# A change to a kernel

A Trainium2 kernel in raw Bass. Each change is traced through the code before it is run; then its result is given, and at the end why.

## The inputs

From the reference program:

~~~python
kernel_name = 'mk_flamingo_gated_d1_seqx_r8_16f9f3'
~~~

The reference program's inputs, by name, type and shape:

~~~text
x: float32 [8, 128, 512]
ctx_4096: float32 [8, 128, 512]
mask_BxSxS2_bk0: bool [8, 128, 128]
g_xattn: float32 [1]
g_ffn: float32 [1]
L0_xattn_position_bias: float32 [32, 128, 128]
L0_xattn_ln_weight: float32 [512]
L0_xattn_w_q: float32 [4096, 512]
L0_xattn_w_k: float32 [4096, 512]
L0_xattn_w_v: float32 [4096, 512]
L0_xattn_w_out: float32 [512, 4096]
L0_ffn_weight: float32 [512, 512]
L0_ffn_weight_scale: float32 [1]
L0_ffn_bias: float32 [512]
~~~

## The kernel

This version passes the check below. Parts that the changes do not touch are left out, as marked.

~~~python
from contextlib import ExitStack
import concourse.bass as bass
from concourse import mybir
ALU = mybir.AluOpType
ACT = mybir.ActivationFunctionType
F32 = mybir.dt.float32
F32R = mybir.dt.float32r
BF16 = mybir.dt.bfloat16
U8 = mybir.dt.uint8
P = 128
BANKS = 8
EPS = 1e-5
# ... lines 13 to 16 left out
class Part:
    def __init__(self, steps, first_step, first_split):
# ... lines 19 to 21 left out
        self.index = {step: n for n, step in enumerate(steps)}
        self.splits = [sum(s[0] not in UNSPLIT for s in steps[:n + 1]) for n in range(len(steps))]
    def bank(self, step):
        return (self.first_step + self.index[step]) % BANKS
    def done(self, step, i=0):
        return self.first_step + self.index[step] + 1 + i * len(self.steps)
    def split(self, step, i=0):
        return self.first_split + self.splits[self.index[step]] + i * self.splits[-1]
    def fillable(self, step, *operands, i=0):
        n = max([self.index[step] - BANKS + 1] + [self.index[s] + 1 for s in operands])
        return max(self.first_step + n, 0) + i * len(self.steps)
def flamingo_layer(nc, x, ctx_rows, mask, g_xattn, g_ffn, pos_bias, ln_weight, w_q, w_k, w_v, w_out,
                   w_ffn, w_ffn_scale, ffn_bias, out):
    B, L, D = x.shape
    HD = w_q.shape[0]
    H = HD // P
    C = D // P
    PAIRS = H // 2
    LOOPS = PAIRS - 2
    HB = B // 2
    assert L == P and D == 4 * P and HB * P == 512
# ... lines 43 to 58 stand in the diff
        ("V", j) for j in range(B // 2)]
    PROJECTIONS = ([("Q", 0, 0), ("Q", 0, 1)] + quarters("A", 0) + quarters("S", 0)
                   + [("Q", 1, 0), ("Q", 1, 1)] + quarters("A", 1)
                   + quarters("S", 1) + [("V", j) for j in range(B // 2)])
    BODY = PROJECTIONS + [("O", b) for b in range(B)]
    TAIL = [("LO", b) for b in range(6)] + [("YT", 0), ("LO", 6), ("LO", 7)]
    for b in range(1, B):
        TAIL += [("YT", b), ("F", b - 1)]
    TAIL += [("F", B - 1)]
    EPILOGUE = (PROJECTIONS[:12] + [("TF", j) for j in range(C)] + PROJECTIONS[12:]
# ... lines 69 to 74 left out
    assert len(ENTRY) % BANKS == 0 and len(BODY) % BANKS == 0 and len(BODY_UNITS) % 2 == 0
# ... lines 76 to 84 left out
    with ExitStack() as stack:
        def sb(name, shape, dtype):
            return stack.enter_context(nc.sbuf_tensor(name, shape, dtype))
        def sem(name):
            return stack.enter_context(nc.semaphore(name))
        banks = [stack.enter_context(nc.psum_tensor(f"bank{k}", [P, 512], F32)) for k in range(BANKS)]
        def halves(name, shape):
            whole = sb(name, [P, 2] + shape[1:], F32R)
            return whole[:, 0], whole[:, 1]
        ctxT = halves("ctxT", [P, C, B * P])
        wqT = halves("wqT", [P, C, P])
        wvT = halves("wvT", [P, C, 2 * P])
# ... lines 97 to 104 stand in the diff
        xT_whole, attnT_whole, v_whole, pT_whole, woT_whole, qT_whole, attn_sum, attn_part, kT, scores_area = layout(
            ("xT", [P, 2, C, B * P], F32R), ("attnT", [P, 2, 2, B * P], F32R), ("v", [P, 2, B, 2 * P], F32R),
            ("pT", [P, 2, B, P], F32R), ("woT", [P, 2, 2, D], F32R), ("qT", [P, 2, B * P], F32R),
            ("attn_sum", [P, 4, 2, P], F32), ("attn_part", [P, 2, 2, P], F32),
            ("kT", [P, 2, 2, B * P], F32R), ("scores_area", [P, 4, 512], F32))
        _, last_rows, _, kept_area, _ = layout(
            ("rows_pad", [P, 2 * 8192 + 4096], F32), ("last_rows", [P, 4, D], F32), ("sum_pad", [P, 1536], F32),
            ("kept_area", [P, 2, 2, B * P], F32), ("scores_pad", [P, 2048], F32))
        sb("overlaid", [P, 2 * 8192 + 4096 + 2048 + 1536 + 4096 + 2048], F32)
        xT, attnT, v, pT, woT, qT, tT, kw = [
            (t[:, 0], t[:, 1]) for t in (xT_whole, attnT_whole, v_whole, pT_whole, woT_whole, qT_whole, tT_whole, kw_whole)]
        last_attnT = (kT[:, :, 0, :], kT[:, :, 1, :])
        woT_of_last = tuple(t.rearrange("p c n -> p (c n)").rearrange("p (s d) -> p s d", s=2) for t in wvT)
        wfT = tuple(t[:, :, 0:D] for t in xT)
        acc = sb("acc", [P, B, D], F32)
        raw = sb("raw", [P, 6, D], F32)
        rows = sb("rows", [P, 2, D], F32)
        blocked = rows
# ... lines 123 to 127 left out
        weight_f32 = sb("weight_f32", [P, 2, C, P], F32)
        probs = scores_area[:, 0:2, :].rearrange("p a (b k) -> p (a b) k", k=P)
        biases = scores_area[:, 2:4, :].rearrange("p a (b k) -> p (a b) k", k=P)
        u3, u4, p1, u2 = [gathered[:, n, :] for n in range(4)]
        ctx_tile = [ctx_area[:, b, :] for b in range(B)]
# ... lines 133 to 135 left out
        y_tile = [rows[:, 0, :], rows[:, 1, :]] + [scores_area[:, n, :] for n in range(4)]
# ... lines 137 to 151 left out
        var_eps = sb("var_eps", [P, B], F32)
        eps_col = sb("eps_col", [P, 1], F32)
        std = sb("std", [P, B], F32)
        rstd = sb("rstd", [P, B], F32)
        sqrt_dummy = sb("sqrt_dummy", [P, 1], F32)
        hvar = sb("hvar", [P, B], F32)
        rms = sb("rms", [P, B], F32)
        rrms = sb("rrms", [P, B], F32)
        shift = sb("shift", [P, B], F32)
        neg_mean = sb("neg_mean", [P, B], F32)
# ... lines 162 to 171 stand in the diff
        kw_ready = {name: sem(f"kw_ready_{name}") for name in ("A1", "S21", "S3", "A22S4")}
        product_done = [None] + [sem(f"product{n}_done") for n in range(1, 8)]
        p1_copied = sem("p1_copied")
        u2_made = sem("u2_made")
        u3_made = sem("u3_made")
        u4_made = sem("u4_made")
        key_blocks = ("C11", "C12", "C21", "C22")
        block_ready = {name: sem(f"ready_{name}") for name in key_blocks}
        block_stored = {name: sem(f"stored_{name}") for name in key_blocks}
# ... lines 181 to 184 left out
        ctx_landed = [sem(f"ctx_landed{b}") for b in range(B)]
# ... lines 186 to 228 left out
        ln_rows_ready = sem("ln_rows_ready")
# ... lines 230 to 246 left out
        def target(part, step):
            kind, n = step[0], step[1]
            bank = banks[part.bank(step)][:, :]
            four = bank.rearrange("p (c n) -> p c n", c=C)
            if kind == "TF":
                return [t[:, :, n * P:(n + 1) * P] for t in wfT] + [four]
            if kind == "PT":
                return [t[:, n * HB:(n + 1) * HB, :] for t in pT] + [four]
            if kind == "V":
                return [t[:, 2 * n:2 * n + 2, :] for t in v] + [bank.rearrange("p (b n) -> p b n", b=2)]
# ... lines 257 to 273 stand in the diff
                return kw_sets[:, u % 2, whole.index(name), :, :]
            return kw_sums[:, ("S3", "S2", "S1").index(name), :, :]
        def key_weight_group(group, u):
            if group == "A1":
                flat, at = kw_sets[:, u % 2, 0:2, :, :], slice(0, 2)
            elif group == "S21":
                flat, at = kw_sums[:, 1:3, :, :], slice(2, 4)
            elif group == "S3":
                flat, at = kw_sums[:, 0:1, :, :], slice(4, 5)
            else:
                flat, at = kw_sets[:, u % 2, 3:5, :, :], slice(5, 7)
            return [t.rearrange("p w c n -> p (w c n)") for t in (flat, kw[0][:, at], kw[1][:, at])]
        def product_bank(product, u):
            return banks[(len(PRODUCTS) * u + PRODUCTS.index(product)) % 6][:, :]
        def key_half(s, half):
            at = slice(half * 512, (half + 1) * 512)
            return kept_area[:, s, 1, at], kT[:, s, 0, at], kT[:, s, 1, at]
        def weight_unit(units, unit):
            kind, s, _ = unit
            flat = weight_f32[:, (units.first_step + units.index[unit]) % 2, :, :]
# ... lines 294 to 299 left out
        def y_target(b):
            return [t[:, :, b * P:(b + 1) * P] for t in ctxT] + [
                banks[tail.bank(("YT", b))][:, :].rearrange("p (c n) -> p c n", c=C)]
        def blocks(part, step):
            bank = banks[part.bank(step)][:, :].rearrange("p (b t n) -> p b t n", b=2, t=2)
# ... lines 305 to 309 left out
        def pT_halves(half):
            return [pT_f32[:, half, :].rearrange("p (b n) -> p b n", b=HB)] + [
                t[:, half * HB:(half + 1) * HB, :] for t in pT]
        block = stack.enter_context(nc.Block())
        @block.sync
        def _(sp):
# ... lines 316 to 318 left out
            def load_q(pair):
                load_blocks(raw_q.rearrange("p c (k a) -> p c k a", a=32), lambda g: wq_blocks[pair, g], wq_landed)
            def load_k(pair):
                load_blocks(raw_k.rearrange("p c (k a) -> p c k a", a=32), lambda g: wk_blocks[pair, g], wk_landed)
            def load_v(pair):
                load_blocks(raw_v.rearrange("p c (k a) -> p c k a", a=32), lambda g: wv_blocks[pair, g], wv_landed)
            def load_o(pair):
                for s in range(2):
                    load_blocks(raw_o[:, s, :].rearrange("p (k a) -> p k a", a=32),
                                lambda g: wo_blocks[pair, g, :, s], wo_landed)
            def load_ctx(b):
                sp.dma_start(ctx_tile[b], ctx_rows[b]).then_inc(ctx_landed[b], 16)
            def load_keys(pair, s):
                sp.dma_start(kept_area[:, s, 1, :], keys[2 * pair + s]).then_inc(keys_landed[s], 16)
            def store_block(name, u):
                s, half = int(name[1]) - 1, int(name[2]) - 1
# ... lines 335 to 346 stand in the diff
                sp.dma_start(acc[:, 2 * j:2 * j + 2, :],
                             x[2 * j:2 * j + 2].rearrange("b p d -> p b d")).then_inc(x_landed[j], 16)
            sp.wait_ge(kw_turned, 4)
            load_k(2)
            sp.dma_start(ln_row, ln_weight.partition_broadcast(P)).then_inc(ln_landed, 16)
            sp.dma_start(mask_u8[:, :, :], mask.rearrange("b q k -> q b k")).then_inc(mask_landed, 16)
            sp.dma_start(pos[:, :, :], pos_pairs[0]).then_inc(pos_landed, 16)
            sp.dma_start(gates[:, 0:1], g_xattn.partition_broadcast(P)).then_inc(gates_landed, 16)
            sp.dma_start(gates[:, 1:2], g_ffn.partition_broadcast(P)).then_inc(gates_landed, 16)
# ... lines 356 to 379 left out
            def load_pos(pair):
                sp.wait_ge(bias_ready, 2 * pair)
                sp.dma_start(pos[:, :, :], pos_pairs[pair]).then_inc(pos_landed, 16)
            def transpose_blocks(pair, s):
                head = 2 * pair + s
# ... lines 385 to 424 left out
            sp.wait_ge(bank_full, epi.done(("TF", C - 1)))
# ... lines 426 to 437 left out
        def _(pool):
# ... lines 439 to 452 left out
            def normalize_probs(head, halves=(0, 1)):
                for half in halves:
                    pool.wait_ge(recips_ready, 2 * head + half + 1)
                    part = probs[:, half * HB:(half + 1) * HB, :]
                    factor = recips[:, half * HB:(half + 1) * HB].unsqueeze(2).to_broadcast([P, HB, P])
                    nc.gpsimd.tensor_tensor(part, part, factor, ALU.mult).then_inc(probs_ready, 1)
            def weight_lo(units, unit, i=0):
                _, flat, hi, lo = weight_unit(units, unit)
                pool.wait_ge(w_hi_ready, units.done(unit, i))
                nc.gpsimd.tensor_tensor(lo, flat, hi.bitcast(F32), ALU.subtract).then_inc(w_ready, 1)
            def attention_lo(step, head):
                hi, lo = attn_slot(step)
                j = step[2]
                pool.wait_ge(attn_hi_ready, 4 * head + j + 1)
                nc.gpsimd.tensor_tensor(lo, attn_sum[:, j, :, :], hi.bitcast(F32),
                                        ALU.subtract).then_inc(attn_ready, 1)
            def transposed_probs_lo(head, half):
# ... lines 470 to 488 stand in the diff
                if name == "S1":
                    pool.wait_ge(kw_turned, 2 * u + 2)
                if u >= 1 and name in ("S1", "S3"):
                    pool.wait_ge(kw_ready["S21" if name == "S1" else "S3"], u)
                if u >= 2 and name == "S4":
                    pool.wait_ge(kw_ready["A22S4"], u - 1)
                if name in ("S2", "S4"):
                    pool.wait_ge(sums_made, 4 * u + (1 if name == "S2" else 2))
                nc.gpsimd.tensor_tensor(key_weights(name, u), key_weights(one, u), key_weights(other, u),
                                        op).then_inc(sums_made, 1)
            def key_weights_lo(group, u):
                flat, hi, lo = key_weight_group(group, u)
                pool.wait_ge(kw_hi[group], u + 1)
                nc.gpsimd.tensor_tensor(lo, flat, hi.bitcast(F32), ALU.subtract).then_inc(kw_ready[group], 1)
            def keys_lo_of(s, pair):
                for half in range(2):
# ... lines 505 to 516 stand in the diff
                    for name in ("S1", "S2", "S3", "S4"):
                        sum_key_weights(name, u + 1)
                    for group in ("A1", "S21", "S3"):
                        key_weights_lo(group, u + 1)
                if u == UNITS - 2:
                    weight_lo(entry_units, ("TQ", 0, 0))
                    keys_lo_of(0, 0)
            weight_lo(entry_units, ("TV", 0, 0))
            pool.wait_ge(mask_ready, 1)
            pool.wait_ge(u3_made, UNITS)
# ... lines 527 to 591 left out
            nc.gpsimd.tensor_tensor(bias_row, bias_row,
                                    tanhs[:, 1:2].to_broadcast([P, D]), ALU.mult).then_inc(gated_bias_ready, 1)
# ... lines 594 to 599 left out
        def _(act):
# ... lines 601 to 603 left out
            def split_hi(part, step, i=0):
                hi, _, bank = target(part, step)
                act.wait_ge(bank_full, part.done(step, i))
                nc.scalar.activation(hi, bank, ACT.Copy).then_inc(hi_ready, 1)
            def weight_hi(units, unit, last_use=None, i=0):
                _, flat, hi, _ = weight_unit(units, unit)
# ... lines 610 to 612 left out
                nc.scalar.activation(hi, flat, ACT.Copy).then_inc(w_hi_ready, 1)
            def attention_part(part, step, i=0):
# ... lines 615 to 618 left out
                nc.scalar.activation(attn_part[:, j % 2, :, :], blocks(part, step)[1],
                                     ACT.Copy).then_inc(attn_part_ready, 1)
            def attention_hi(part, step, i=0):
                act.wait_ge(evacuated, part.done(step, i))
                nc.scalar.activation(attn_slot(step)[0], attn_sum[:, step[2], :, :],
                                     ACT.Copy).then_inc(attn_hi_ready, 1)
# ... lines 625 to 637 left out
            def transposed_probs_hi(head, half, last_read):
                whole, hi, _ = pT_halves(half)
# ... lines 640 to 642 left out
                nc.scalar.activation(hi, whole, ACT.Copy).then_inc(pT_hi_ready, 1)
            def exps(head, halves=(0, 1)):
                for half in halves:
                    act.wait_ge(max_ready, 2 * head + half + 1)
                    for b in range(half * HB, (half + 1) * HB):
# ... lines 648 to 654 left out
            def turn_hi(turn):
                hi, _, bank = turn_target(turn)
                act.wait_ge(turned, turn_index[turn] + 1)
                nc.scalar.activation(hi, bank, ACT.Copy).then_inc(turned_hi, 1)
            def key_weights_hi(group, u):
                flat, hi, _ = key_weight_group(group, u)
                act.wait_ge(*{"A1": (kw_turned, 2 * u + 1), "S21": (sums_made, 4 * u + 2),
                              "S3": (sums_made, 4 * u + 3), "A22S4": (sums_made, 4 * u + 4)}[group])
                if u >= 1:
                    act.wait_ge(product_done[{"A1": 2, "S21": 5, "S3": 7, "A22S4": 3}[group]], u)
                nc.scalar.activation(hi, flat, ACT.Copy).then_inc(kw_hi[group], 1)
            def copy_p1(u):
                act.wait_ge(product_done[1], u + 1)
                if u >= 1:
                    act.wait_ge(u2_made, u)
                nc.scalar.activation(p1, product_bank(1, u), ACT.Copy).then_inc(p1_copied, 1)
            def keys_hi(s, pair):
                for half in range(2):
# ... lines 673 to 686 stand in the diff
                    act.wait_ge(var_ready, 1)
                    nc.scalar.activation(std[:, :], var_eps[:, :], ACT.Sqrt).then_inc(std_ready, 1)
                if u == 4:
                    act.wait_ge(var_ready, 2)
                    nc.scalar.activation(rms[:, :], hvar[:, :], ACT.Sqrt).then_inc(std_ready, 1)
                if 4 <= u < 4 + B:
                    normalize_x(u - 4)
                if u + 1 < UNITS:
                    key_weights_hi("S21", u + 1)
                if 5 <= u < 5 + B:
                    turn_hi(("XT", u - 5))
                if u + 1 < UNITS:
                    key_weights_hi("S3", u + 1)
                    key_weights_hi("A22S4", u + 1)
# ... lines 701 to 766 left out
            for j in range(C):
                hi, _, bank = target(epi, ("TF", j))
                act.wait_ge(bank_full, epi.done(("TF", j)))
                nc.scalar.activation(hi, bank, ACT.Copy, scale=scale_col[:, 0:1]).then_inc(hi_ready, 1)
# ... lines 771 to 782 left out
            def gate_acc(b):
                act.wait_ge(evacuated, epi.done(("O", b)))
                nc.scalar.activation(acc[:, b, :], acc[:, b, :], ACT.Copy,
# ... lines 786 to 793 left out
            def tail_std(b):
# ... lines 795 to 797 left out
                nc.scalar.activation(neg_mean[:, b:b + 1], mean_var[:, b, 0:1], ACT.Copy,
                                     scale=-1.0).then_inc(mean_negated, 1)
            def tail_rows(b):
                act.wait_ge(norm_ready, b + 1)
                act.wait_ge(mean_negated, b + 1)
                nc.scalar.activation(shift[:, b:b + 1], neg_mean[:, b:b + 1], ACT.Copy,
# ... lines 804 to 809 left out
            def split_y_hi(b):
                hi, _, bank = y_target(b)
                act.wait_ge(bank_full, tail.done(("YT", b)))
                nc.scalar.activation(hi, bank, ACT.Copy).then_inc(y_hi_ready, 1)
# ... lines 814 to 826 left out
        def _(pe):
            def transpose_chunks(bank, tile_of, n=C):
                for c in range(n):
                    last = nc.tensor.transpose(bank[:, c * P:(c + 1) * P], tile_of(c), ident[:, :])
                return last
# ... lines 832 to 839 left out
            def both(pair, pick):
                return [pick(t) for t in pair]
            def project(part, step, i, *operands):
                half = step[2]
                pe.wait_ge(evacuated, part.fillable(step, *operands, i=i))
                products(banks[part.bank(step)][:, :],
                         [(both(wqT, lambda t: t[:, c, :]),
                           both(xT, lambda t: t[:, c, half * 512:(half + 1) * 512]))
                          for c in range(C)]).then_inc(bank_full, 1)
            def values(part, j, i, *operands):
                step = ("V", j)
                pe.wait_ge(evacuated, part.fillable(step, *operands, i=i))
                for b in (2 * j, 2 * j + 1):
                    last = products(banks[part.bank(step)][:, (b % 2) * 2 * P:(b % 2 + 1) * 2 * P],
                                    [(both(ctxT, lambda t: t[:, c, b * P:(b + 1) * P]),
                                      both(wvT, lambda t: t[:, c, :])) for c in range(C)])
# ... lines 856 to 859 left out
            def scores(part, s, j, pair, i=0):
                step = ("S", s, j)
                pe.wait_ge(evacuated, part.fillable(step, ("Q", s, j // 2), i=i))
                pe.wait_ge(k_ready, 4 * pair + 2 * s + j // 2 + 1)
                for b in (2 * j, 2 * j + 1):
                    last = two_pass(banks[part.bank(step)][:, (b % 2) * 2 * P:(b % 2 + 1) * 2 * P],
# ... lines 866 to 868 left out
            def attend(part, step, head, i=0):
# ... lines 870 to 876 left out
                for b in (2 * j, 2 * j + 1):
                    last = two_pass(banks[part.bank(step)][:, (b % 2) * 2 * P:(b % 2 + 1) * 2 * P],
                                    both(v, lambda t: t[:, b, s * P:(s + 1) * P]),
                                    pT_whole[:, :, b, :])
                last.then_inc(bank_full, 1)
            def project_out(part, step, attn, wo, i=0):
                b = step[1]
                pe.wait_ge(evacuated, part.fillable(step, i=i))
                products(banks[part.bank(step)][:, :],
                         [(both(attn, lambda t: t[:, s, b * P:(b + 1) * P]),
# ... lines 887 to 905 stand in the diff
                        3: ("S4", ctxT, ctx_quarter(1, 1)), 4: ("A22", tT, lambda t, c: t[:, 3, c, :]),
                        5: ("S1", tT, lambda t, c: t[:, 1, c, :]), 6: ("S2", tT, lambda t, c: t[:, 0, c, :]),
                        7: ("S3", tT, lambda t, c: t[:, 2, c, :])}
            def multiply(product, u):
                group, used, value = {1: ("A1", block_ready["C11"], u), 2: ("A1", u2_made, u),
                                      6: ("S21", block_ready["C22"], u), 5: ("S21", u3_made, u),
                                      7: ("S3", block_ready["C21"], u), 4: ("A22S4", block_ready["C12"], u),
                                      3: ("A22S4", p1_copied, u + 1)}[product]
                pe.wait_ge(kw_ready[group], u + 1)
                if value >= 1:
                    pe.wait_ge(used, value)
                name, rows_T, quarter = OPERANDS[product]
                w = KEY_WEIGHTS.index(name)
                m = 0
                for c in range(2):
                    for s, t in ((0, 0), (0, 1), (1, 0)):
                        last = nc.tensor.matmul(product_bank(product, u), kw[s][:, w, c, :], quarter(rows_T[t], c),
# ... lines 923 to 935 stand in the diff
            pe.wait_ge(block_ready["C22"], UNITS)
            pe.wait_ge(turned_split, len(TURNS))
            pe.wait_ge(w_ready, entry_units.done(("TQ", 0, 0)))
            project(entry, ("Q", 0, 0), 0)
            project(entry, ("Q", 0, 1), 0)
            pe.wait_ge(block_ready["C21"], UNITS)
            pe.wait_ge(block_ready["C12"], UNITS)
            for j in range(B // 2):
                scores(entry, 0, j, 0)
# ... lines 945 to 982 left out
            for j in range(C):
                pe.wait_ge(wf_landed[j // 2], 16)
                pe.wait_ge(evacuated, epi.fillable(("TF", j)))
                transpose_chunks(banks[epi.bank(("TF", j))],
# ... lines 987 to 998 left out
            for half in range(2):
# ... lines 1000 to 1002 left out
                transpose_chunks(banks[epi.bank(step)],
                                 lambda c: probs[:, half * HB + c, :]).then_inc(bank_full, 1)
# ... lines 1005 to 1011 left out
            def bank_freed(n):
                if n < BANKS:
                    pe.wait_ge(evacuated, tail.first_step + n - BANKS + 1)
                else:
                    kind, b = TAIL[n - BANKS]
                    pe.wait_ge({"LO": rows_added, "YT": y_split, "F": finished}[kind], b + 1)
            for n, (kind, b) in enumerate(TAIL):
                step = (kind, b)
                bank_freed(n)
                if kind == "LO":
                    pe.wait_ge(attn_ready, 4 * (H - 1) + b // 2 + 1)
                    products(banks[tail.bank(step)][:, :],
                             [(both(last_attnT, lambda t: t[:, s, b * P:(b + 1) * P]),
                               both(woT_of_last, lambda t: t[:, s, :])) for s in range(2)]).then_inc(bank_full, 1)
                elif kind == "YT":
                    pe.wait_ge(y_ready, b + 1)
                    transpose_chunks(banks[tail.bank(step)],
                                     lambda c: y_tile[b % 6][:, c * P:(c + 1) * P]).then_inc(bank_full, 1)
                else:
                    pe.wait_ge(y_split, b + 1)
                    products(banks[tail.bank(step)][:, :],
                             [(both(ctxT, lambda t: t[:, c, b * P:(b + 1) * P]),
                               both(wfT, lambda t: t[:, c, :])) for c in range(C)]).then_inc(bank_full, 1)
        @block.vector
        def _(dve):
# ... lines 1037 to 1041 left out
            def split_lo(part, step, i=0):
                hi, lo, bank = target(part, step)
                dve.wait_ge(hi_ready, part.split(step, i))
                nc.vector.tensor_tensor(lo, bank, hi.bitcast(F32), ALU.subtract).then_inc(evacuated, 1)
            def transpose_weights(units, unit, landed, i=0):
                source, flat, _, _ = weight_unit(units, unit)
                dve.wait_ge({"TQ": wq_landed, "TV": wv_landed, "TO": wo_landed, "TP": wo_landed}[unit[0]], landed)
                if units is not entry_units or units.index[unit] >= 2:
                    dve.wait_ge(w_ready, units.done(unit, i) - 2)
                nc.vector.transpose(flat, source).then_inc(w_transposed, 1)
            def score_steps(part, s, i, head):
# ... lines 1053 to 1057 left out
                    nc.vector.tensor_tensor(probs[:, 2 * j:2 * j + 2, :], blocks(part, ("S", s, j))[1],
                                            biases[:, 2 * j:2 * j + 2, :], ALU.add).then_inc(score_half_ready, 1)
                def add_first(j):
                    dve.wait_ge(score_half_ready, 4 * head + j + 1)
                    nc.vector.tensor_tensor(probs[:, 2 * j:2 * j + 2, :], blocks(part, ("S", s, j))[0],
                                            probs[:, 2 * j:2 * j + 2, :], ALU.add).then_inc(evacuated, 1)
                def maximum(half):
                    cols = slice(half * HB, (half + 1) * HB)
# ... lines 1066 to 1084 left out
            def block_probs(head, half, first=False):
# ... lines 1086 to 1089 left out
                nc.vector.transpose(blocked[:, half, :].rearrange("p (b n) -> p b n", b=HB),
                                    probs[:, half * HB:(half + 1) * HB, :]).then_inc(probs_blocked, 1)
            def invert_sums(head, half):
                cols = slice(half * HB, (half + 1) * HB)
                dve.wait_ge(exps_ready, 2 * head + half + 1)
                nc.vector.tensor_reduce(safe_sums[:, cols], sums[:, cols, :], mybir.AxisListType.X,
                                        ALU.max).then_inc(sums_safe, 1)
                dve.wait_ge(sums_safe, 2 * head + half + 1)
                nc.vector.reciprocal(recips[:, cols], safe_sums[:, cols]).then_inc(recips_ready, 1)
            def accumulate(part, step, i=0):
                b = step[1]
                dve.wait_ge(bank_full, part.done(step, i))
                nc.vector.tensor_tensor(acc[:, b, :], banks[part.bank(step)][:, :], acc[:, b, :],
                                        ALU.add).then_inc(evacuated, 1)
            def turn_lo(turn):
                _, lo, bank = turn_target(turn)
# ... lines 1106 to 1124 stand in the diff
                    dve.wait_ge(kw_ready["A22S4"], u - 1)
                    dve.wait_ge(sums_made, 4 * (u - 1))
                for s in range(2):
                    nc.vector.transpose(kw_sets[:, u % 2, 2 * s:2 * s + 2, :, :].rearrange("p w c n -> p (w c) n"),
                                        raw_k[:, :, s * P:(s + 1) * P]).then_inc(kw_turned, 1)
            def add_product(product, u, rest, rest_made, total, made):
                dve.wait_ge(product_done[product], u + 1)
                dve.wait_ge(rest_made, u + 1)
                nc.vector.tensor_tensor(total, product_bank(product, u), rest, ALU.add).then_inc(made, 1)
            def add_to_block(name, product, u, rest, rest_made):
                if u >= 1:
                    dve.wait_ge(block_stored[name], 16 * u)
                add_product(product, u, rest, rest_made, staged[:, key_blocks.index(name), :], block_ready[name])
# ... lines 1138 to 1155 left out
                chained(nc.vector.tensor_tensor(rms[:, :], var, rstd[:, :], ALU.mult))
                chained(nc.vector.tensor_tensor(hvar[:, :], rms[:, :], rstd[:, :], ALU.mult))
                nc.vector.tensor_scalar_add(hvar[:, :], hvar[:, :], EPS).then_inc(var_ready, 1)
            def rms_factors():
                dve.wait_ge(std_ready, 2)
                chained(nc.vector.reciprocal(rrms[:, :], rms[:, :]))
            def weigh_rows(b):
                dve.wait_ge(x_normalized, b + 1)
                if b >= 2:
                    dve.wait_ge(turned, turn_index[("XT", b - 2)] + 1)
# ... lines 1166 to 1189 stand in the diff
                    turn_key_weights(u + 2)
                add_to_block("C21", 4, u, u3, u3_made)
                add_to_block("C12", 3, u, u4, u4_made)
                if u < 3:
                    for b in range(3 * u, min(3 * u + 3, B)):
                        row_stats(b)
                if u == 2:
                    variance()
                if u == 3:
# ... lines 1199 to 1205 left out
                if 5 <= u < 5 + B:
                    turn_lo(("XT", u - 5))
# ... lines 1208 to 1239 left out
            for half in range(2):
                landed, hi, lo = key_half(0, half)
                dve.wait_ge(k_hi_ready, 4 + half + 1)
                nc.vector.tensor_tensor(lo, landed, hi.bitcast(F32), ALU.subtract).then_inc(k_ready, 1)
# ... lines 1244 to 1246 left out
            for s in range(2):
                _, flat, hi, lo = weight_unit(entry_units, ("TV", s, 1))
                dve.wait_ge(w_hi_ready, entry_units.done(("TV", s, 1)))
                nc.vector.tensor_tensor(lo, flat, hi.bitcast(F32), ALU.subtract).then_inc(w_ready, 1)
# ... lines 1251 to 1302 left out
            for j in range(C):
                hi, lo, bank = target(epi, ("TF", j))
                dve.wait_ge(hi_ready, epi.split(("TF", j)))
                nc.vector.scalar_tensor_tensor(out=lo, in0=bank, scalar=scale_col[:, 0:1], in1=hi.bitcast(F32),
                                               op0=ALU.mult, op1=ALU.subtract).then_inc(evacuated, 1)
# ... lines 1308 to 1324 left out
            def add_gated(b):
# ... lines 1326 to 1328 left out
                nc.vector.scalar_tensor_tensor(out=acc[:, b, :], in0=banks[tail.bank(step)][:, :],
# ... lines 1330 to 1350 left out
            def finish(b):
# ... lines 1352 to 1354 left out
                nc.vector.scalar_tensor_tensor(out=out_rows[b], in0=banks[tail.bank(step)][:, :],
                                               scalar=tanhs[:, 1:2], in1=out_rows[b],
                                               op0=ALU.mult, op1=ALU.add).then_inc(finished, 1)
            def split_y_lo(b):
                hi, lo, bank = y_target(b)
                dve.wait_ge(y_hi_ready, b + 1)
                nc.vector.tensor_tensor(lo, bank, hi.bitcast(F32), ALU.subtract).then_inc(y_split, 1)
# ... lines 1362 to 1403 left out
~~~

## The check

Each version is built for the chip and then run in the instruction-level simulator with its race detector on. The run must end, and the outputs must be finite and agree with the reference within bounds. A version can fail by a data race, a semaphore race, a deadlock, NaN or inf, wrong values, a read of memory that it has not written, or a refusal by the build. The simulator fills memory that was never written with NaN and refuses most reads of bytes that still belong to an earlier tile.

## Change 1, to the kernel above

~~~diff
--- before.py
+++ after.py
@@ -43,16 +43,9 @@
     UNITS = PAIRS
     PRODUCTS = [1, 2, 6, 5, 7, 4, 3]
     KEY_WEIGHTS = ["A11", "A12", "S2", "S1", "S3", "A22", "S4"]
-    TURNS = []
-    for b in range(HB):
-        TURNS += [("CT", b), ("CT", b + HB)]
-        if b >= 1:
-            TURNS += [("TT", b - 1, 0), ("TT", b - 1, 1)]
-    TURNS += [("TT", HB - 1, 0), ("TT", HB - 1, 1)]
-    CONTEXT_TURNS = len(TURNS)
-    TURNS += [("XT", b) for b in range(B)]
+    CONTEXT_TURNS = [b + far for b in range(HB) for far in (0, HB)]
+    TURNS = [("XT", b) for b in range(B)]
     turn_index = {turn: n for n, turn in enumerate(TURNS)}
-    CONTEXT_IN = turn_index[("CT", B - 1)] + 1
     def quarters(kind, s):
         return [(kind, s, j) for j in range(B // 2)]
     ENTRY = [("Q", 0, 0), ("Q", 0, 1)] + quarters("S", 0) + [("Q", 1, 0), ("Q", 1, 1)] + quarters("S", 1) + [
@@ -97,8 +90,8 @@
         def layout(*tensors):
             with ExitStack() as scope:
                 return [scope.enter_context(nc.sbuf_tensor(*tensor)) for tensor in tensors]
-        ctx_area, t_rows, tT_whole, kw_whole, _, kw_sets, kw_sums, _, staged, gathered = layout(
-            ("ctx_area", [P, B, D], F32), ("t_rows", [P, HB, 4, 2 * P], F32),
+        ctx_area, t_f32, tT_whole, kw_whole, _, kw_sets, kw_sums, _, staged, gathered = layout(
+            ("ctx_area", [P, B, D], F32), ("t_f32", [P, 4, 2, HB * P], F32),
             ("tT", [P, 2, 4, 2, 512], F32R), ("kw", [P, 2, 7, 2, P], F32R), ("kw_pad", [P, 512], F32),
             ("kw_sets", [P, 2, 5, 2, P], F32), ("kw_sums", [P, 3, 2, P], F32), ("kept_pad", [P, 256 + 2048], F32),
             ("staged", [P, 4, 512], F32), ("gathered", [P, 4, 512], F32))
@@ -162,10 +155,22 @@
         bank_full = sem("bank_full")
         hi_ready = sem("hi_ready")
         evacuated = sem("evacuated")
+        ctx_turned = sem("ctx_turned")
+        far_copied = sem("far_copied")
+        near_hi = sem("near_hi")
+        near_split = sem("near_split")
+        far_hi = sem("far_hi")
+        far_split = sem("far_split")
+        t_made = [sem(f"t_made{b}") for b in range(HB)]
+        t21_hi = sem("t21_hi")
+        t21_split = sem("t21_split")
+        t21_split_last = sem("t21_split_last")
+        t34_hi = sem("t34_hi")
+        t34_split_first = sem("t34_split_first")
+        t34_split_last = sem("t34_split_last")
         turned = sem("turned")
         turned_hi = sem("turned_hi")
         turned_split = sem("turned_split")
-        t_rows_made = [sem(f"t_rows_made{b}") for b in range(HB)]
         kw_turned = sem("kw_turned")
         sums_made = sem("sums_made")
         kw_hi = {name: sem(f"kw_hi_{name}") for name in ("A1", "S21", "S3", "A22S4")}
@@ -257,17 +262,19 @@
             assert kind == "Q"
             half = step[2]
             return [t[:, half * 512:(half + 1) * 512] for t in qT] + [bank]
+        def context_target(b):
+            return [t[:, :, b * P:(b + 1) * P] for t in ctxT] + [
+                banks[b][:, :].rearrange("p (c n) -> p c n", c=C)]
+        far_copy = rows.rearrange("p r (h c n) -> p (r h) c n", h=2, c=2)
+        def t_target(b, pair):
+            return [t[:, 2 * pair:2 * pair + 2, :, b * P:(b + 1) * P].rearrange("p t c n -> p (t c) n")
+                    for t in (t_f32, *tT)]
         def turn_bank(turn):
-            n = turn_index[turn]
-            return banks[n % BANKS if n < CONTEXT_TURNS else 6 + n % 2]
+            return banks[6 + turn_index[turn] % 2]
         def turn_target(turn):
-            kind, b = turn[0], turn[1]
+            b = turn[1]
             bank = turn_bank(turn)[:, :].rearrange("p (c n) -> p c n", c=C)
-            rows_at = slice(b * P, (b + 1) * P)
-            if kind == "TT":
-                return [t[:, 2 * turn[2]:2 * turn[2] + 2, :, rows_at].rearrange("p t c n -> p (t c) n")
-                        for t in tT] + [bank]
-            return [t[:, :, rows_at] for t in (xT if kind == "XT" else ctxT)] + [bank]
+            return [t[:, :, b * P:(b + 1) * P] for t in xT] + [bank]
         def key_weights(name, u):
             whole = ("A11", "A12", "A21", "A22", "S4")
             if name in whole:
@@ -335,12 +342,11 @@
                 sp.wait_ge(block_ready[name], u + 1)
                 sp.dma_start(keys[2 * u + s, :, half * 512:(half + 1) * 512],
                              staged[:, key_blocks.index(name), :]).then_inc(block_stored[name], 16)
-            load_ctx(0)
-            load_ctx(HB)
+            for b in CONTEXT_TURNS[0:4]:
+                load_ctx(b)
             load_k(0)
-            for b in range(1, HB):
+            for b in CONTEXT_TURNS[4:B]:
                 load_ctx(b)
-                load_ctx(b + HB)
             sp.wait_ge(kw_turned, 2)
             load_k(1)
             for j in range(B // 2):
@@ -470,19 +476,10 @@
                 whole, hi, lo = pT_halves(half)
                 pool.wait_ge(pT_hi_ready, 2 * head + half + 1)
                 nc.gpsimd.tensor_tensor(lo, whole, hi.bitcast(F32), ALU.subtract).then_inc(pT_ready, 1)
-            def t_rows_of(b):
-                near, far = ctx_tile[b], ctx_tile[b + HB]
-                pool.wait_ge(ctx_landed[b], 16)
-                pool.wait_ge(ctx_landed[b + HB], 16)
-                half = D // 2
-                for at, one, other, made in ((1, far[:, 0:half], near[:, 0:half], 0),
-                                             (2, far[:, half:D], far[:, 0:half], 0),
-                                             (0, far[:, half:D], t_rows[:, b, 1, :], 1),
-                                             (3, near[:, half:D], t_rows[:, b, 0, :], 3)):
-                    if made:
-                        pool.wait_ge(t_rows_made[b], made)
-                    nc.gpsimd.tensor_tensor(t_rows[:, b, at, :], one, other,
-                                            ALU.subtract).then_inc(t_rows_made[b], 1)
+            def t_lo(b, pair, split):
+                whole, hi, lo = t_target(b, pair)
+                pool.wait_ge((t21_hi, t34_hi)[pair], b + 1)
+                nc.gpsimd.tensor_tensor(lo, whole, hi.bitcast(F32), ALU.subtract).then_inc(split, 1)
             def sum_key_weights(name, u):
                 one, other, op = {"S1": ("A21", "A22", ALU.add), "S2": ("S1", "A11", ALU.subtract),
                                   "S3": ("A11", "A21", ALU.subtract), "S4": ("A12", "S2", ALU.subtract)}[name]
@@ -505,12 +502,18 @@
                     landed, hi, lo = key_half(s, half)
                     pool.wait_ge(k_hi_ready, 4 * pair + 2 * s + half + 1)
                     nc.gpsimd.tensor_tensor(lo, landed, hi.bitcast(F32), ALU.subtract).then_inc(k_ready, 1)
-            t_rows_of(1)
-            t_rows_of(2)
-            for name in ("S1", "S2", "S3", "S4"):
-                sum_key_weights(name, 0)
-            for group in ("A1", "S21", "S3"):
-                key_weights_lo(group, 0)
+            t_lo(0, 0, t21_split)
+            t_lo(1, 0, t21_split)
+            sum_key_weights("S1", 0)
+            sum_key_weights("S2", 0)
+            key_weights_lo("A1", 0)
+            t_lo(2, 0, t21_split)
+            key_weights_lo("S21", 0)
+            sum_key_weights("S3", 0)
+            sum_key_weights("S4", 0)
+            t_lo(0, 1, t34_split_first)
+            t_lo(1, 1, t34_split_first)
+            key_weights_lo("S3", 0)
             for u in range(UNITS):
                 key_weights_lo("A22S4", u)
                 if u + 1 < UNITS:
@@ -673,14 +676,39 @@
                     landed, hi, _ = key_half(s, half)
                     act.wait_ge(keys_landed[s], 16 * pair + 16)
                     nc.scalar.activation(hi, landed, ACT.Copy).then_inc(k_hi_ready, 1)
-            for turn in TURNS[:CONTEXT_TURNS]:
-                if turn == ("TT", 2, 0):
-                    key_weights_hi("A1", 0)
-                turn_hi(turn)
-            for group in ("S21", "S3", "A22S4"):
-                key_weights_hi(group, 0)
+            def context_hi(b, ready):
+                hi, _, bank = context_target(b)
+                act.wait_ge(ctx_turned, CONTEXT_TURNS.index(b) + 1)
+                nc.scalar.activation(hi, bank, ACT.Copy).then_inc(ready, 1)
+            def copy_far(b):
+                act.wait_ge(ctx_turned, CONTEXT_TURNS.index(b + HB) + 1)
+                nc.scalar.activation(far_copy[:, b, :, :], context_target(b + HB)[2][:, 0:2, :],
+                                     ACT.Copy).then_inc(far_copied, 1)
+            def t_hi(b, pair):
+                whole, hi, _ = t_target(b, pair)
+                act.wait_ge(t_made[b], 2 * pair + 2)
+                nc.scalar.activation(hi, whole, ACT.Copy).then_inc((t21_hi, t34_hi)[pair], 1)
+            for b in range(2):
+                copy_far(b)
+                context_hi(b, near_hi)
+                t_hi(b, 0)
+                t_hi(b, 1)
+            key_weights_hi("A1", 0)
+            for b in range(2, HB):
+                copy_far(b)
+                context_hi(b, near_hi)
+                t_hi(b, 0)
+            key_weights_hi("S21", 0)
+            copy_p1(0)
+            t_hi(2, 1)
+            t_hi(3, 1)
+            key_weights_hi("S3", 0)
+            key_weights_hi("A22S4", 0)
+            for b in range(HB, B):
+                context_hi(b, far_hi)
             for u in range(UNITS):
-                copy_p1(u)
+                if u >= 1:
+                    copy_p1(u)
                 if u + 1 < UNITS:
                     key_weights_hi("A1", u + 1)
                 if u == 3:
@@ -887,19 +915,12 @@
                            both(wo, lambda t: t[:, s, :])) for s in range(2)]).then_inc(bank_full, 1)
             pe.wait_ge(ident_ready, 1)
             def turn(step):
-                n, kind, b = turn_index[step], step[0], step[1]
-                if kind == "CT":
-                    pe.wait_ge(ctx_landed[b], 16)
-                elif kind == "TT":
-                    pe.wait_ge(t_rows_made[b], 4)
-                else:
-                    pe.wait_ge(ln_rows_ready, b + 1)
-                if n >= BANKS:
-                    pe.wait_ge(turned_split, n - BANKS + 1 if n < CONTEXT_TURNS else max(n - 1, CONTEXT_TURNS))
-                tile_of = {"CT": lambda c: ctx_tile[b][:, c * P:(c + 1) * P],
-                           "TT": lambda c: t_rows[:, b, 2 * step[-1] + c // 2, c % 2 * P:(c % 2 + 1) * P],
-                           "XT": lambda c: rows[:, b % 2, c * P:(c + 1) * P]}[kind]
-                transpose_chunks(turn_bank(step), tile_of).then_inc(turned, 1)
+                n, b = turn_index[step], step[1]
+                pe.wait_ge(ln_rows_ready, b + 1)
+                if n >= 2:
+                    pe.wait_ge(turned_split, n - 1)
+                transpose_chunks(turn_bank(step),
+                                 lambda c: rows[:, b % 2, c * P:(c + 1) * P]).then_inc(turned, 1)
             def ctx_quarter(inner, half):
                 return lambda t, c: t[:, 2 * inner + c, half * 512:(half + 1) * 512]
             OPERANDS = {1: ("A11", ctxT, ctx_quarter(0, 0)), 2: ("A12", ctxT, ctx_quarter(1, 0)),
@@ -923,13 +944,18 @@
                                                 start=(m == 0), stop=(m == 5))
                         m += 1
                 last.then_inc(product_done[product], 1)
-            for step in TURNS[:CONTEXT_TURNS]:
-                turn(step)
-            pe.wait_ge(turned_split, CONTEXT_IN)
+            for b in CONTEXT_TURNS:
+                pe.wait_ge(ctx_landed[b], 16)
+                transpose_chunks(banks[b], lambda c: ctx_tile[b][:, c * P:(c + 1) * P]).then_inc(ctx_turned, 1)
+            FIRST_WAITS = {1: [(near_split, HB)], 2: [],
+                           6: [(t21_split, 3), (t21_split_last, 1), (t_made[2], 4)], 5: [(t_made[3], 4)],
+                           7: [(t34_split_first, 2), (t34_split_last, 2), (far_split, 1)], 4: [(far_split, 2)],
+                           3: [(far_split, HB)]}
             for u in range(UNITS):
                 for product in PRODUCTS:
-                    if u == 0 and product == 6:
-                        pe.wait_ge(turned_split, CONTEXT_TURNS)
+                    if u == 0:
+                        for signal, value in FIRST_WAITS[product]:
+                            pe.wait_ge(signal, value)
                     multiply(product, u)
                     if product == 7 and 5 <= u < 5 + B:
                         turn(("XT", u - 5))
@@ -1106,19 +1132,25 @@
                 hi = turn_target(turn)[0]
                 dve.wait_ge(turned_hi, turn_index[turn] + 1)
                 nc.vector.tensor_tensor(lo, bank, hi.bitcast(F32), ALU.subtract).then_inc(turned_split, 1)
-            def t_rows_of(b):
-                near, far = ctx_tile[b], ctx_tile[b + HB]
-                dve.wait_ge(ctx_landed[b], 16)
-                dve.wait_ge(ctx_landed[b + HB], 16)
-                half = D // 2
-                for at, one, other, made in ((1, far[:, 0:half], near[:, 0:half], 0),
-                                             (2, far[:, half:D], far[:, 0:half], 0),
-                                             (0, far[:, half:D], t_rows[:, b, 1, :], 1),
-                                             (3, near[:, half:D], t_rows[:, b, 0, :], 3)):
+            def make_t(b, pair):
+                near, far = context_target(b)[2], context_target(b + HB)[2]
+                at = slice(b * P, (b + 1) * P)
+                dve.wait_ge(far_copied, b + 1)
+                for n, one, other, made in (((1, far_copy[:, b, :, :], near[:, 0:2, :], 0),
+                                             (0, far[:, 2:4, :], t_f32[:, 1, :, at], 1)),
+                                            ((2, far[:, 2:4, :], far_copy[:, b, :, :], 0),
+                                             (3, near[:, 2:4, :], t_f32[:, 0, :, at], 2)))[pair]:
                     if made:
-                        dve.wait_ge(t_rows_made[b], made)
-                    nc.vector.tensor_tensor(t_rows[:, b, at, :], one, other,
-                                            ALU.subtract).then_inc(t_rows_made[b], 1)
+                        dve.wait_ge(t_made[b], made)
+                    nc.vector.tensor_tensor(t_f32[:, n, :, at], one, other, ALU.subtract).then_inc(t_made[b], 1)
+            def context_lo(b, hi_done, n, split):
+                hi, lo, bank = context_target(b)
+                dve.wait_ge(hi_done, n)
+                nc.vector.tensor_tensor(lo, bank, hi.bitcast(F32), ALU.subtract).then_inc(split, 1)
+            def t_lo(b, pair, split):
+                whole, hi, lo = t_target(b, pair)
+                dve.wait_ge((t21_hi, t34_hi)[pair], b + 1)
+                nc.vector.tensor_tensor(lo, whole, hi.bitcast(F32), ALU.subtract).then_inc(split, 1)
             def turn_key_weights(u):
                 dve.wait_ge(wk_landed, 64 * (u + 1))
                 if u >= 2:
@@ -1166,24 +1198,32 @@
                 nc.vector.scalar_tensor_tensor(out=rows[:, b % 2, :], in0=acc[:, b, :],
                                                scalar=rrms[:, b:b + 1], in1=ln_row,
                                                op0=ALU.mult, op1=ALU.mult).then_inc(ln_rows_ready, 1)
-            t_rows_of(0)
-            turn_lo(("CT", 0))
-            turn_lo(("CT", HB))
+            for b in range(2):
+                make_t(b, 0)
+                context_lo(b, near_hi, b + 1, near_split)
+                make_t(b, 1)
             turn_key_weights(0)
-            turn_lo(("CT", 1))
-            turn_lo(("CT", HB + 1))
-            turn_lo(("TT", 0, 0))
-            turn_lo(("TT", 0, 1))
-            t_rows_of(3)
-            for turn in TURNS[6:CONTEXT_TURNS]:
-                if turn == ("TT", 2, 0):
-                    turn_key_weights(1)
-                turn_lo(turn)
+            for b in range(2, HB):
+                make_t(b, 0)
+                context_lo(b, near_hi, b + 1, near_split)
+            t_lo(3, 0, t21_split_last)
+            make_t(2, 1)
+            make_t(3, 1)
             dve.wait_ge(bounds_set, 2)
             for u in range(UNITS):
+                if u == 0:
+                    t_lo(2, 1, t34_split_last)
+                    t_lo(3, 1, t34_split_last)
                 add_to_block("C11", 2, u, p1, p1_copied)
                 add_product(6, u, p1, p1_copied, u2, u2_made)
+                if u == 0:
+                    context_lo(HB, far_hi, 1, far_split)
+                    context_lo(HB + 1, far_hi, 2, far_split)
                 add_product(5, u, u2, u2_made, u4, u4_made)
+                if u == 0:
+                    turn_key_weights(1)
+                    context_lo(HB + 2, far_hi, 3, far_split)
+                    context_lo(HB + 3, far_hi, 4, far_split)
                 add_product(7, u, u2, u2_made, u3, u3_made)
                 add_to_block("C22", 5, u, u3, u3_made)
                 if u + 2 < UNITS:
~~~

### Trace

1. Hunks in order.
- Constants: `CONTEXT_TURNS` becomes a list and `TURNS` holds only XT; `CONTEXT_IN` goes.
- Layout: `t_rows` becomes `t_f32`.
- Semaphores: `t_rows_made` (4) goes; twelve single ones and four `t_made` arrive.
- Targets: context tile b lives in `banks[b]`; `far_copy` views `rows`; `turn_bank` is 6 or 7.
- Sync: context load order.
- Pool: `t_lo` replaces `t_rows_of`; prologue order.
- Scalar: `context_hi`, `copy_far`, `t_hi`; early `copy_p1(0)`.
- Tensor: eight transposes, `FIRST_WAITS`.
- Vector: `make_t`, `context_lo`, `t_lo`; `turn_key_weights(1)` moves into u=0.

2. Space and views. `t_f32` is 4·2·512 = 4096 floats and `t_rows` was 4·4·256 = 4096, so every later offset stays. `rows` holds 1024 floats; `p r (h c n) -> p (r h) c n` gives [P,4,2,128]. `t_target` slices [P,2,2,128] with steps 1024 and 512, which merge to four rows of step 512. `context_target` gives [P,4,128] on all three. Shapes agree.

3. Does `xT` overwrite live `t_f32`? `xT` covers floats 0 to 8191 of the overlay, meaning `ctx_area` and `t_f32`. Its first write is `turn_hi(("XT", 0))` at u=5, behind `turned`. PE has by then waited on `t21_split` 3, `t21_split_last` 1, `t34_split_first` 2 and `t34_split_last` 2 at u=0, and those are the last `t_f32` readers. The context transposes are PE's own earlier work. Ordered.

4. Is the arithmetic the same after the transpose? Old rows: 1 = far0−near0, 0 = far1−row1, 2 = far1−far0, 3 = near1−row0. New: n=1 is `far_copy − near[:, 0:2]`, n=0 is `far[:, 2:4] − t_f32[:, 1]`, n=2 is `far[:, 2:4] − far_copy`, n=3 is `near[:, 2:4] − t_f32[:, 0]`. They match. The PSUM section of the Trainium skill says a Vector instruction given two PSUM tensor inputs reads the second as zeros; here each has one PSUM and one SBUF input, so none is lost.

5. `t_made[b]` values: 1 after n=1; n=0 waits 1 and makes 2; n=2 makes 3; n=3 waits 2 and makes 4. The increments are all Vector's, in queue order. `t_hi(b,0)` waits 2 and `t_hi(b,1)` waits 4, so both sources are complete. `t21_hi` and `t34_hi` rise in order b=0,1,2,3, matching `b + 1`. Each split semaphore has one incrementing engine: Pool for `t21_split` and `t34_split_first`, Vector for the two `_last` ones. No wait can be met by another engine's increment.

6. Context turns: order 0,4,1,5,2,6,3,7. `copy_far(0)` waits `ctx_turned` 2, `context_hi(0)` waits 1, `copy_far(3)` waits 8. Each transpose has a fresh bank, so none needs a free-bank wait.

7. Product banks at u=0: 1→0, 2→1, 6→2, 5→3, 7→4, 4→5, 3→0.
- Products 1 and 2: `near_split` 4 comes from `context_lo(3)`, later on the Vector queue than `make_t(0,1)` and `make_t(1,1)`. Vector is strict FIFO, so banks 0 and 1 are finished with.
- Product 6: `t_made[2]` 4 frees bank 2, and pair 0 is split for all four b (3+1).
- Product 5: `t_made[3]` 4 frees bank 3.
- Product 7: `far_split` 1 frees bank 4; pair 1 is split.
- Product 4: `far_split` 2 frees bank 5.
- Product 3: reads far rows, `far_split` 4; bank 0 is free by `p1_copied` 1.
The later products at u=1 keep their old waits. Banks 6 and 7 first return to PE at XT 0, after `far_split` 4; XT n=2 waits `turned_split` 1 and XT 7 waits 6, each the same bank's previous user.

8. Deadlock check across queues. Scalar: `t_hi(0,1)` needs `make_t(0,1)`, which follows `context_lo(0)`, which needs `near_hi` 1, issued earlier. `key_weights_hi("A1",0)` needs `kw_turned` 1, from Vector after b=1 with no wait on A1. `key_weights_hi("S21",0)` needs sums 2; Pool reaches them after `t21_hi` 2. Pool's `t_lo(2,0)` needs `t21_hi` 3, issued by Scalar before S21.

`copy_p1(0)` needs product 1: `near_split` 4 and `kw_ready["A1"]` 1, neither dependent on later Scalar work. Vector's `t_lo(3,0)` needs `t21_hi` 4, issued earlier. `t_hi(2,1)` and `t_hi(3,1)` need `make_t`, placed before the loop. S3 hi needs sums 3; Pool makes it after S21 lo. Vector then needs `t34_hi` 4, available without C11.

9. Vector at u=0: product 6 needs nothing from Vector later than `make_t(2,1)`. `context_lo(4)` and `(5)` need `far_hi` 2, issued without a wait for anything on Vector later than `make_t(3, 1)`. Product 5 precedes product 7. `turn_key_weights(1)` needs `wk_landed` 128; `load_k(1)` is gated by `kw_turned` 2, long met. Pool's S1 for u=1 waits `kw_turned` 4, and PE needs no u=1 weights before product 3 of u=0. Product 3 needs `far_split` 4 and `kw_ready["A22S4"]` 1, both reached. `turn_key_weights(2)` then finds sums 4 and that group ready. No cycle.

10. Is `far_copy` disturbed? `weigh_rows` writes `rows` from a later u, after Vector has waited for `t34_hi` 4, which Scalar raises only after `t_made[3]` 4, the last of `make_t`. Other early users of `rows` may stand in left-out lines. Left-out uses of turn counts are not visible either; the printed `len(TURNS)` waits scale to 8, and XT increments `turned_split` eight times.

11. Do two engines meet in one bank? After `copy_far(0)`, Scalar issues `context_hi(0)` reading bank 0 with only a `ctx_turned` wait. Vector's `make_t(0,0)` reads bank 0 after `far_copied` 1. Nothing orders these two reads; the same holds for b=1,2,3. The Trainium skill's PSUM section says reads against reads also raise a collision on silicon. No byte is written by either, so they are not a memory data race in the ordinary sense; only a detector that counts read pairs on a bank would object. The printed lines do not decide that.

12. Are the remaining cross-engine bank uses ordered? Far banks: `context_hi(4)` to `(7)` follow `t_hi(2,1)` and `t_hi(3,1)`, so every `make_t` read is complete. `context_lo` always waits its hi. PE writes wait for all readers by step 7. That leaves only the read pair.

13. Semaphore total: +16−4 = 12 more; the whole count cannot be formed here. `t_lo` on Pool touches SBUF only, as GpSimd requires.

14. Weighing: values, bank reuse, overlay and queue order all close. The riskiest access is the unordered pair of reads of banks 0 to 3; write conflicts there are closed by `(near_split, HB)` and `t_made`. The forecast is a pass, with a bank conflict as the main alternative.

Verdict before the run: it passes the check (chance of passing: 71 in 100).

### Result

The version failed with a data race.

~~~text
PsumBankConflict: PSUM bank conflict (core 0): DVE READ(bank0) and the earlier Activation READ(bank0) both use PSUM bank 0, partitions 0-31, and nothing orders them: the earlier instruction is Activation instruction #3 and engine DVE is only synchronized with Activation instructions through #2.
Prior Instruction I-1177 : ACT Activation wait:S[ctx_turned]>=1 out=[dt.float32r@ctxT_set:[[8192, 128], [1024, 4], [1, 128]]] in=[dt.float32@bank0_set:[[512, 128], [1, 512]], 0, 1, 0] func=ActivationFunctionType.Copy  update:S[near_hi]++1
Current Instruction I-4249 : DVE TensorTensor wait:S[far_copied]>=1 out=[dt.float32@t_f32_set+1024:[[4096, 128], [512, 2], [1, 128]]] in=[dt.float32@rows_set:[[1024, 128], [1, 256]], dt.float32@bank0_set:[[512, 128], [1, 256]]] op=AluOpType.subtract  update:S[t_made0]++1
~~~

## Trying a fix

Step 11 found it: I-1177 is `context_hi(0)`, I-4249 the first subtraction of `make_t(0, 0)`, both reading bank 0. `far_copied` synchronizes DVE only through Activation #2; #3 signals `near_hi`. `make_t` has to wait for that count too, for every b.

~~~diff
--- before.py
+++ after.py
@@ -1137,4 +1137,5 @@
                 at = slice(b * P, (b + 1) * P)
                 dve.wait_ge(far_copied, b + 1)
+                dve.wait_ge(near_hi, b + 1)
                 for n, one, other, made in (((1, far_copy[:, b, :, :], near[:, 0:2, :], 0),
                                              (0, far[:, 2:4, :], t_f32[:, 1, :, at], 1)),
~~~

Each `context_hi(b, near_hi)` now finishes before Vector reads bank b. Scalar's far reads of banks 4 to 7 already follow `t_made[b]` 4. No cycle appears: what Scalar waits for before `context_hi(b)` comes earlier on the Vector queue, `kw_turned` 1 included. No semaphore or space is added. The remaining risk is a second fault, likely in left-out uses of `rows`, overlaid areas or turn counts, that the first conflict hid. Chance of passing: 83 in 100.

The patched version passed the check.

The run confirms that waiting for `near_hi` b+1 in `make_t` orders the reads of banks 0 to 3; the patched version was not run on a chip. It is a cure: both reads of each near bank stay, now in a fixed order. The pair 1 calls, already behind `context_lo`, gain nothing, so the wait could stand for pair 0 alone. Two forecast claims are false. Scalar also waits for `ctx_turned`, which Tensor raises, not Vector. And not all of Scalar's far reads follow `t_made[b]` 4: those of `context_hi(b + HB, far_hi)` do, but `copy_far(b)` reads its bank before `make_t` does, ordered by `far_copied`.

## Why change 1 failed

The rule: two engines may not use one PSUM bank and partition quadrant with nothing ordering them, reads included. The Trainium skill's PSUM page states it and the message applies it.

In the passing kernel the T rows were subtracted from `ctx_tile` in SBUF, and `turn_lo` waited for `turned_hi` before its bank read.

A chip would be harmed when the reads overlap: the page measured mostly wrong data. This kernel's overlap on a chip was not run.

The trace in hindsight. Step 11 found the exact pair and then dropped it: "they are not a memory data race in the ordinary sense" and "The printed lines do not decide that."

It assumed without support that read pairs might not count, although the page it cited counts them as collisions. Step 14 repeated the error by ranking the conflict as a mere alternative at 71.

Step 12 is right that the far banks are closed: `t_hi(b, 1)` waits for `t_made[b]` 4 for all b. The patched version left the far reads as they were and passed. The recounts in steps 2, 5 and 6 hold.

To carry over. When a change makes two engines access the same PSUM bank and quadrant, for reading or writing, check that something orders the accesses, such as a wait by the second engine for a count that is reached only once the first engine's access has completed. Treat an unordered pair of reads as a bank conflict, not as harmless.
